# A change to a kernel

A Trainium2 kernel in raw Bass. Each change is traced through the code before it is run; then its result is given, and at the end why.

## The inputs

From the reference program:

~~~python
kernel_name = 'mk_gnn_preln_d4_gnn_r16_8eb32e'
~~~

The reference program's inputs, by name, type and shape:

~~~text
x: float32 [3125, 256]
src: int32 [103125]
dst: int32 [103125]
edge_type_64: int32 [103125]
edge_type_8: int32 [103125]
node_type_4: int32 [3125]
L0_gnn_k_linears: float32 [4, 256, 256]
L0_gnn_q_linears: float32 [4, 256, 256]
L0_gnn_v_linears: float32 [4, 256, 256]
L0_gnn_a_linears: float32 [4, 256, 256]
L0_gnn_relation_att: float32 [8, 4, 64, 64]
L0_gnn_relation_msg: float32 [8, 4, 64, 64]
L0_gnn_relation_pri: float32 [8, 4]
L0_gnn_skip: float32 [4]
L1_gnn_weight: float32 [256, 256]
L1_gnn_attn_l: float32 [4, 64]
L1_gnn_attn_r: float32 [4, 64]
L2_gnn_W_gc: float32 [256, 256]
L2_gnn_b_gc: float32 [256]
L2_gnn_W_res: float32 [256, 256]
L2_gnn_b_res: float32 [256]
L2_gnn_Wg: float32 [256, 64]
L2_gnn_bg: float32 [64]
L2_gnn_w1: float32 [64, 256, 512]
L2_gnn_b1: float32 [64, 512]
L2_gnn_w2: float32 [64, 512, 256]
L2_gnn_b2: float32 [64, 256]
L2_gnn_gamma: float32 [256]
L2_gnn_beta: float32 [256]
L3_gnn_query_emb: float32 [256]
L3_gnn_Wq: float32 [256, 256]
L3_gnn_bq: float32 [256]
L3_gnn_Wk: float32 [256, 256]
L3_gnn_bk: float32 [256]
L3_gnn_Wv: float32 [256, 256]
L3_gnn_bv: float32 [256]
L3_gnn_rel_w: float32 [64, 64]
L3_gnn_Wo: float32 [256, 256]
L3_gnn_bo: float32 [256]
L3_gnn_gamma: float32 [256]
L3_gnn_beta: float32 [256]
~~~

## The kernel

This version passes the check below. Parts that the changes do not touch are left out, as marked.

~~~python
import concourse.bass as bass
from concourse import mybir
from contextlib import ExitStack, contextmanager
F32, BF16, I32, U32 = mybir.dt.float32, mybir.dt.bfloat16, mybir.dt.int32, mybir.dt.uint32
ALU, ACT, AX = mybir.AluOpType, mybir.ActivationFunctionType, mybir.AxisListType
P = 128
N, E, D = 3125, 103125, 256
H, DK = 4, 64
NT, R8, R64 = 4, 8, 64
NB = -(-N // P)
NBP = NB + 1
NP = NBP * P
G = 4
# ... lines 14 to 17 left out
BI = 4
NBT = NI // BI
QS = 4
# ... lines 21 to 31 left out
class Stage:
    def __init__(self, nc, name):
        self.nc, self.name, self.ctx, self.sems = nc, name, ExitStack(), []
    def sb(self, name, shape, dt=F32):
        return self.ctx.enter_context(self.nc.sbuf_tensor(f"{self.name}_{name}", shape, dt))
    def ps(self, name, shape, dt=F32):
        return self.ctx.enter_context(self.nc.psum_tensor(f"{self.name}_{name}", shape, dt))
    def sem(self, name):
        s = self.nc.alloc_semaphore(f"{self.name}_{name}")
        self.sems.append(s)
        return s
    def sems_of(self, name, k):
        return [self.sem(f"{name}{i}") for i in range(k)]
# ... lines 45 to 55 left out
def rows(t, start, count=P):
    return t[bass.ds(start, count), :]
# ... lines 58 to 91 left out
def layer0_nodes(nc, A, T, K):
    with Stage(nc, "l0n") as S:
# ... lines 94 to 163 left out
        x_in, x_used = S.sems_of("x_in", 2), S.sems_of("x_used", 2)
        var_ready, root_ready = S.sems_of("var_ready", 2), S.sems_of("root_ready", 2)
        h_ready, t_ps, turned_in = S.sems_of("h_ready", 2), S.sems_of("t_ps", 2), S.sem("turned_in")
        typ_in = S.sem("typ_in")
        hT_ready, qkv_ps, kv_ready = (S.sem(k) for k in ("hT_ready", "qkv_ps", "kv_ready"))
        q_split, turn = S.sems_of("q_split", 2), S.sem("turn")
        big_ps, big_out, tab_ready, tab_out = S.sem("big_ps"), S.sem("big_out"), S.sems_of("tab_ready", 2), S.sems_of("tab_out", 2)
# ... lines 171 to 174 left out
        x0_in, rec_in, stored, itf_in, mask_built, sig_done = (S.sem(k) for k in ("x0_in", "rec_in", "stored", "itf_in", "mask_built", "sig_done"))
# ... lines 176 to 183 left out
        def _(sp):
            def load_types(i, count=2 * P):
                at_least(sp, hT_ready, i)
                r = snap(sp, i * (2 * P))
                sp.dma_start(typ[:, :, :].rearrange("p u n -> p (u n)")[:, 0:count],
                             A["node_type_4"].rearrange("(o n) -> o n", o=1)[:, bass.ds(r, count)].to_broadcast([P, count])).then_inc(typ_in, 16)
# ... lines 190 to 208 left out
            def step(i, more, last=False):
# ... lines 210 to 212 left out
                for u in range(2):
# ... lines 214 to 216 left out
                    sp.sem_inc(turn, 1)
# ... lines 218 to 241 left out
        def _(pool):
# ... lines 243 to 269 left out
            for i in range(NI):
                e0 = pool.value_load(K["items"][0:1, 0, i:i + 1], min_val=0, max_val=E)
                pool.dma_start(K["recs"][:, i, :, :].rearrange("p g c -> p (g c)"),
                               T["rec"][bass.ds(e0, EW), :].rearrange("(p g) c -> p (g c)", g=G)).then_inc(recs_in, 16)
            pool.wait_ge(recs_in, 16 * (NI + 1))
        @block.vector
        def _(dve):
# ... lines 277 to 307 left out
            def block_counts():
# ... lines 309 to 313 left out
                dve.sem_inc(cnt_built, 1)
# ... lines 315 to 355 left out
            def item_rows():
# ... lines 357 to 372 left out
                dve.tensor_scalar(K["items"][0:1, 3, :], K["items"][0:1, 2, :], QS - 1, None, ALU.bitwise_and)
# ... lines 374 to 384 left out
            def onehots(k):
                at_least(dve, oh_used, k)
                c0 = snap(dve, k * (HS * HG))
                for c in range(HS):
                    for out, w, v in ((ohl, P, lof), (ohh, NBP, hif)):
                        last = dve.tensor_tensor(out[c].rearrange("p (g k) -> p g k", g=HG), K["iota"][0:EC, 0:w].unsqueeze(1).to_broadcast([EC, HG, w]),
                                                 v[:, bass.ds(c0 + c * HG, HG)].unsqueeze(2).to_broadcast([EC, HG, w]), ALU.is_equal)
                last.then_inc(oh_built, 1)
            def normal(i):
                for u in range(2):
# ... lines 395 to 397 left out
                    dve.sem_inc(h_ready[u], 1)
                    dve.sem_inc(x_used[u], 1)
# ... lines 400 to 407 left out
            def split(i):
                for u in range(2):
                    at_least(dve, tab_out[u], snap(dve, i * 32))
                    dve.wait_ge(kv_ready, snap(dve, i + 1))
# ... lines 412 to 442 left out
        def _(pe):
# ... lines 444 to 457 left out
            def step(i, more):
# ... lines 459 to 473 left out
                pe.wait_ge(kv_ready, n)
# ... lines 475 to 482 left out
            def block_offsets():
                pe.wait_ge(cnt_built, 1)
                pe.matmul(pOff[:, 0:1], cnt[:, 0:NBP], ones[0:EC, :], start=True, stop=True)
                pe.matmul(pOff[:, 1:2], cnt[:, 1:NBP + 1], ones[0:EC, :], start=True, stop=True).then_inc(off_ps, 1)
            def item_starts():
                pe.wait_ge(nit_built, 1)
                pe.matmul(pOff[:, 2:3], lower[:, :], nit[:, :], start=True, stop=True).then_inc(ist_ps, 1)
            def item_sums():
                pe.wait_ge(val_built, 1)
                for j in range(2):
                    last = pe.matmul(pVal[j], ones[0:NBP, :], val[:, j, :], start=True, stop=True)
                last.then_inc(val_ps, 1)
            def degrees(k):
                pe.wait_ge(oh_built, snap(pe, k + 1))
                for c in range(HS):
                    for g in range(HG):
                        last = pe.matmul(pDeg, ohl[c][:, g * P:(g + 1) * P], ohh[c][:, g * NBP:(g + 1) * NBP], start=False, stop=False)
                last.then_inc(oh_used, 1)
            turn_rows(0)
            pe.wait_ge(types_real, 1)
            pe.transpose(pOff_t, ntr[:, :], K["ident"][0:NB, 0:NB]).then_inc(types_ps, 1)
            pe.wait_ge(w_in, 48)
            step(0, True)
            block_offsets()
            item_starts()
            step(1, True)
            item_sums()
            pe.wait_ge(rows_built, 1)
            pe.matmul(pDeg, zb[:, :], zb[:, 0:NBP], start=True, stop=False)
            with pe.Fori(FIRST, STEPS - 1) as i:
                step(snap(pe, i + 0), True)
                degrees(snap(pe, i - FIRST))
            step(STEPS - 1, False)
            degrees(HK // HS - 1)
            pe.matmul(pDeg, zb[:, :], zb[:, 0:NBP], start=False, stop=True).then_inc(deg_ps, 1)
        @block.scalar
        def _(act):
            def roots(i):
                for u in range(2):
                    root(nc, act, mv[:, u, :], K["eps"], var_ready[u], root_ready[u], snap(act, i + 1))
            def turned(i):
                at_least(act, hT_ready, i)
                for u in range(2):
                    act.wait_ge(t_ps[u], snap(act, i + 1))
                    act.activation(hR[:, :, u, :], pT[u][:, 0:2, :], ACT.Relu).then_inc(turned_in, 1)
            def step(i, more):
                n = snap(act, i + 1)
                if more:
                    roots(n)
                for u in range(2):
                    at_least(act, q_split[u], i)
                act.wait_ge(qkv_ps, n)
                act.activation(qs[:, :, :].rearrange("p u n -> p (u n)"), pQ[:, :], ACT.Copy)
                act.activation(kv[:, :, :, :], pKV[:, :, :, :], ACT.Copy).then_inc(kv_ready, 1)
                if more:
                    turned(n)
                for u in range(2):
                    at_least(act, tab_out[u], snap(act, i * 32))
                    for c in range(8):
                        k, hd = c // 4, c % 4
                        act.wait_ge(big_ps, snap(act, i * 16 + (u * 8 + c + 1)))
                        act.activation(tab[:, u, :, k, hd * DK:(hd + 1) * DK], pB[c % 2][:, :, :], ACT.Copy).then_inc(big_out, 1)
                    act.wait_ge(big_out, snap(act, i * 16 + (u * 8 + 8)))
                    act.sem_inc(tab_ready[u], 1)
            act.dma_start(skip[:, :], A["L0_gnn_skip"].rearrange("(o t) -> o t", o=1).to_broadcast([P, NT])).then_inc(skip_in, 16)
            act.wait_ge(blank, 1)
            act.dma_start(nty[0:NB - 1, :], A["node_type_4"][0:(NB - 1) * P].rearrange("(b p) -> b p", p=P)).then_inc(nodes_in, 16)
            act.dma_start(nty[NB - 1:NB, 0:N - (NB - 1) * P], A["node_type_4"][(NB - 1) * P:N].rearrange("(o p) -> o p", o=1)).then_inc(nodes_in, 16)
            for t, a in ((src, A["src"]), (dst, A["dst"]), (t8, A["edge_type_8"]), (t64, A["edge_type_64"])):
                act.dma_start(t[:, :], a.rearrange("(p t) -> p t", p=EC)).then_inc(edges_in, 16)
            act.wait_ge(skip_in, 16)
            act.activation(sig[:, :], skip[:, :], ACT.Sigmoid).then_inc(sig_done, 1)
            act.wait_ge(consts, 1)
            roots(0)
            turned(0)
            run_ahead(act, STEPS, step)
            act.wait_ge(deg_clip, 1)
            act.activation(dego[:, :], dego[:, :], ACT.Sqrt).then_inc(deg_root, 1)
def attention_items(nc, name, table, ridx, q, agg, T, K, rel=None):
    with Stage(nc, name) as S:
# ... lines 563 to 573 stand in the diff
        fl = S.sb("fl", [BI * G * H, P], BF16)
        flT = S.sb("flT", [P, BI * G, 2, H], BF16)
        crow = S.sb("crow", [1, BI * G, 2, H], BF16)
        oneb = S.sb("oneb", [1, P], BF16)
        cand = S.sb("cand", [P, BI, G, H])
        ch = S.sb("ch", [P, H, BI + 1])
        mxb = S.sb("mxb", [P, 2, H, BI + 1], BF16)
        df = S.sb("df", [P, 2, H, BI])
        fac = S.sb("fac", [P, 2, H, BI])
        z = S.sb("z", [P, BI * G * H])
        w = S.sb("w", [P, 2, BI, G, H])
        ohf = S.sb("ohf", [P, 2, G, P])
        vw = S.sb("vw", [P, VS, G, H, HV])
        part = S.sb("part", [P, H, HV])
        acc = S.sb("acc", [P, BI, H, HV])
        pQE = [S.ps(f"pQE{j}", [P, G, D]) for j in range(2)]
        pA = [S.ps(f"pA{j}", [P, 512]) for j in range(2)]
        pC = S.ps("pC", [P, 512])
        pD = S.ps("pD", [P, 512])
        pS = pC[0:BI * G * H, 0:P]
        pM = pC[:, 128:256].rearrange("p (i g k h) -> p i g k h", i=BI, g=G, k=2)
        pSh = pC[:, 256:320].rearrange("p (k h) -> p k h", k=BI * G)
# ... lines 596 to 608 stand in the diff
            etb = S.sb("etb", [P, NI * G], BF16)
            pidi = S.sb("pidi", [P, 1], I32)
            pT = [pD[:, :].bitcast(BF16).rearrange("p (c k) -> p c k", c=8), pA[0][:, :].bitcast(BF16).rearrange("p (c k) -> p c k", c=8)]
            dlf_done, rows_bf, rows_ps, rows_T, rows_out, pen_in, pen_d, pen_set = (
                S.sem(k) for k in ("dlf_done", "rows_bf", "rows_ps", "rows_T", "rows_out", "pen_in", "pen_d", "pen_set"))
        else:
            relw = S.sb("relw", [R64, 3, DK], BF16)
            erow = S.sb("erow", [R64, BI * G * P], BF16)
            ohrT = S.sb("ohrT", [R64, 2, BI * G, P], BF16)
            erow_in = S.sem("erow_in")
        LAST = NI * G - 7 * P
        block = S.block()
        def live(m):
            return 0 <= m < NBT
        @block.sync
        def _(sp):
            if first:
                sp.wait_ge(rows_T, 1)
                sp.dma_start(T["drow"][0:7 * P, :].rearrange("(c k) p -> k c p", k=P), dT[:, 0, 0:7, :]).then_inc(rows_out, 16)
                sp.dma_start(T["drow"][7 * P:NI * G, :], dT[0:LAST, 0, 7, :]).then_inc(rows_out, 16)
                sp.wait_ge(rows_T, 2)
                sp.dma_start(T["erow"][0:7 * P, :].rearrange("(c k) p -> k c p", k=P), dT[:, 1, 0:7, :]).then_inc(rows_out, 16)
                sp.dma_start(T["erow"][7 * P:NI * G, :], dT[0:LAST, 1, 7, :]).then_inc(rows_out, 16)
                sp.wait_ge(rows_out, 64)
            else:
                sp.dma_start(relw[:, :, :].rearrange("p j d -> p (j d)"), rel[:, :]).then_inc(relw_in, 16)
            def load_rows(m):
                if m >= 2:
                    sp.wait_ge(ohT_ready, m - 1)
                sp.dma_start(drow[:, m % 2, :], T["drow"].rearrange("(o m k) p -> o m (k p)", o=1, m=NBT)[:, m, :].to_broadcast([P, BI * G * P])).then_inc(drow_in[m % 2], 16)
                if not first:
                    if m >= 1:
                        sp.wait_ge(ohrT_ready, m)
# ... lines 642 to 650 stand in the diff
                sp.wait_ge(item_done, n + 1)
                sp.dma_start(agg[bass.ds(b0, P), :], acc[:, n % BI, :, :].rearrange("p h c -> p (h c)"), cond=ends).then_inc(stored[n % BI], 16)
            load_rows(0)
            load_queries(0)
            if first:
                for h in range(H):
                    sp.dma_start(K["pen"][bass.ds(h, BI * G, H), :, 1:P + 1], T["drow"].rearrange("(m k) p -> k m p", k=BI * G)).then_inc(pen_in, 16)
            load_rows(1)
            for n in range(1, NI + 12):
                if n < NI:
                    if n % BI == 0 and n // BI + 1 < NBT:
                        load_rows(n // BI + 1)
                    load_queries(n)
                if n >= 12:
                    store(n - 12)
            for u in range(BI):
                sp.wait_ge(stored[u], 16 * (NI // BI))
        @block.gpsimd
        def _(pool):
            pool.memset(crow[:, :, 0, :], 0.0)
            pool.memset(crow[:, :, 1, :], BIG)
            pool.memset(oneb[:, :], 1.0)
            pool.memset(ch[:, :, 0:1], -BIG)
            pool.memset(acc[:, BI - 1, :, :], 0.0)
            if first:
                pool.memset(K["pen"][:, :, 0:1], -BIG)
                pool.memset(K["pn"][:, :, :, 0:1], -BIG)
                pool.iota(pidi[:, :], pattern=[[0, 1]], base=0, channel_multiplier=1)
            pool.drain().then_inc(consts, 1)
            for n in range(NI):
                if n >= SK:
                    pool.wait_ge(vwa_ready, n - SK + 1)
                    pool.wait_ge(vwd_ready, n - SK + 1)
# ... lines 684 to 689 stand in the diff
            if first:
                recf = K["recs"][:, :, :, :].bitcast(F32)
                dve.tensor_tensor(dlf, recf[:, :, :, 2], K["itf"][:, :, 0:1].to_broadcast([P, NI, G]), ALU.subtract).then_inc(dlf_done, 1)
                dve.tensor_copy(etb[:, :], recf[:, :, :, 3].rearrange("p i g -> p (i g)"))
                dve.wait_ge(dlf_done, 1)
                dve.tensor_scalar(K["dlb"][:, :, :], dlf, -1.0, float(P), ALU.max, ALU.min).then_inc(rows_bf, 1)
                dve.tensor_copy(K["pidx"][:, :], pidi[:, :])
                itp = K["itf"][:, :, 2].rearrange("p (m j) -> p m j", j=BI)
                for h in range(H):
                    dve.tensor_copy(K["pn"][:, :, h, 1:BI + 1], itp)
                dve.drain().then_inc(prelude_done, 1)
                dve.wait_ge(prelude_done, 1)
            def onehots(m):
                if m >= 2:
                    dve.wait_ge(ohf_ready, BI * (m - 1))
                    dve.wait_ge(m_ps, m - 1)
                dve.tensor_tensor(oh[:, m % 2, :, :], K["iotab"][:, :].unsqueeze(1).to_broadcast([P, BI * G, P]),
                                  K["dlb"][:, BI * m:BI * m + BI, :].rearrange("p i g -> p (i g)").unsqueeze(2).to_broadcast([P, BI * G, P]),
                                  ALU.is_equal).then_inc(oh_ready, 1)
            def turned_onehots(m):
                dve.wait_ge(drow_in[m % 2], 16 * (m // 2 + 1))
                if m >= 2:
                    dve.wait_ge(qe_ps, BI * (m - 1))
                    dve.wait_ge(sh_ps, m - 1)
                dve.tensor_scalar(ohT[:, m % 2, :, :].rearrange("p k e -> p (k e)"), drow[:, m % 2, :], K["pidx"][:, 0:1], None, ALU.is_equal).then_inc(ohT_ready, 1)
                if not first:
                    dve.wait_ge(erow_in, 16 * (m + 1))
                    dve.tensor_scalar(ohrT[:, m % 2, :, :].rearrange("p k e -> p (k e)"), erow[:, :], K["pidx"][0:R64, 0:1], None, ALU.is_equal).then_inc(ohrT_ready, 1)
            def keys(n):
                dve.wait_ge(kv_ready[n % SK], 16 * G * (n // SK + 1))
                dve.wait_ge(qe_ps, n + 1)
                if not first:
                    key = kv[:, n % SK, :, 0:D].rearrange("p g (h d) -> p g h d", h=H)
                    dve.tensor_tensor(key, key, pR.unsqueeze(2).to_broadcast([P, G, H, DK]), ALU.add).then_inc(key_done, 1)
            def products(n):
                if not first:
                    dve.wait_ge(key_done, n + 1)
                dve.tensor_tensor(prod[:, n % 2, :, :], pQE[n % 2][:, :, :], kv[:, n % SK, :, 0:D], ALU.mult).then_inc(prod_done, 1)
            def scores(n):
                m, j = n // BI, n % BI
                dve.wait_ge(prod_done, n + 1)
                dve.tensor_reduce(sc[:, m % 2, G * H * j:G * H * (j + 1)], prod[:, n % 2, :, :].rearrange("p g (h d) -> p (g h) d", h=H), AX.X, ALU.add).then_inc(sc_ready, 1)
            def run_max(m):
                dve.wait_ge(s_ps, m + 1)
                if first and m == 0:
                    dve.wait_ge(pen_set, 1)
                dve.tensor_tensor_scan(run[:, :], K["pen"][:, m, 0:P], pS, 0.0, ALU.add, ALU.max).then_inc(run_done, 1)
            def run_ends(m):
                dve.wait_ge(run_done, m + 1)
                if m >= 1:
                    dve.wait_ge(fl_ps, m)
                dve.scalar_tensor_tensor(out=fl[:, :], in0=K["pen"][:, m, 1:P + 1], scalar=0.0, in1=run[:, :], op0=ALU.is_lt, op1=ALU.mult).then_inc(fl_ready, 1)
            def candidates(m):
                dve.wait_ge(m_ps, m + 1)
                dve.tensor_copy(cand[:, :, :, :], pM[:, :, :, 1, :])
                dve.drain()
                dve.tensor_tensor(cand[:, :, :, :], pM[:, :, :, 0, :], cand[:, :, :, :], ALU.subtract).then_inc(cand_done, 1)
                if m >= 1:
                    dve.tensor_copy(ch[:, :, 0], mxb[:, (m - 1) % 2, :, BI])
            def block_max(m):
                dve.wait_ge(cand_done, m + 1)
                dve.tensor_reduce(ch[:, :, 1:BI + 1].rearrange("p h i -> p i h"), cand[:, :, :, :].rearrange("p i g h -> p i h g"), AX.X, ALU.max).then_inc(ch_done, 1)
            def node_max(m):
                dve.wait_ge(ch_done, m + 1)
                dve.tensor_tensor_scan(mxb[:, m % 2, :, :].rearrange("p h i -> p (h i)"), K["pn"][:, m, :, :].rearrange("p h i -> p (h i)"),
                                       ch[:, :, :].rearrange("p h i -> p (h i)"), 0.0, ALU.add, ALU.max).then_inc(mx_ready, 1)
            def drop(m):
                dve.wait_ge(mx_ready, m + 1)
                dve.tensor_tensor(df[:, m % 2, :, :], mxb[:, m % 2, :, 0:BI], mxb[:, m % 2, :, 1:BI + 1], ALU.subtract).then_inc(d1_done, 1)
            def drop_new(m):
                dve.wait_ge(d1_done, m + 1)
                dve.scalar_tensor_tensor(out=df[:, m % 2, :, :], in0=K["pn"][:, m, :, 1:BI + 1], scalar=2.0, in1=df[:, m % 2, :, :], op0=ALU.mult, op1=ALU.add).then_inc(df_ready, 1)
            def shifted(m):
                dve.wait_ge(sh_ps, m + 1)
                if m >= 1:
                    dve.wait_ge(w_ready, m)
                dve.tensor_tensor(z[:, :], sc[:, m % 2, :], pSh.rearrange("p k h -> p (k h)"), ALU.subtract).then_inc(z_ready, 1)
            def weigh(n):
                m, j, v = n // BI, n % BI, n % VS
                dve.wait_ge(w_ready, m + 1)
                if n >= VS:
                    dve.wait_ge(a_ps, n - VS + 1)
                dve.tensor_copy(vw[:, v, :, :, DK], w[:, m % 2, j, :, :])
                dve.tensor_tensor(vw[:, v, AW:G, :, 0:DK], kv[:, n % SK, AW:G, D:2 * D].rearrange("p g (h d) -> p g h d", h=H),
                                  w[:, m % 2, j, AW:G, :].unsqueeze(3).to_broadcast([P, G - AW, H, DK]), ALU.mult).then_inc(vwd_ready, 1)
            def rescale(n):
                m, j = n // BI, n % BI
                dve.wait_ge(fac_ready, m + 1)
                if n:
                    dve.wait_ge(item_done, n)
                dve.tensor_tensor(part[:, :, :], acc[:, (n - 1) % BI, :, :], fac[:, m % 2, :, j].unsqueeze(2).to_broadcast([P, H, HV]), ALU.mult).then_inc(part_done, 1)
            def merge(n):
                dve.wait_ge(part_done, n + 1)
                dve.wait_ge(a_ps, n + 1)
                if n >= BI:
                    dve.wait_ge(stored[n % BI], 16 * (n // BI))
                dve.tensor_tensor(acc[:, n % BI, :, :], part[:, :, :], pA[n % 2][:, 0:H * HV].rearrange("p (h c) -> p h c", h=H), ALU.add).then_inc(item_done, 1)
            turned_onehots(0)
            for t in range(-BI, NI + BI):
                m, j = divmod(t, BI)
                n, r, x = t + BI, t - 3, t - 1
                if first and t == -2:
                    dve.wait_ge(pen_in, 16 * H)
                    dve.tensor_tensor(K["pen"][:, :, 1:P], K["pen"][:, :, 1:P], K["pen"][:, :, 2:P + 1], ALU.subtract).then_inc(pen_d, 1)
                    dve.wait_ge(pen_d, 1)
                    dve.tensor_scalar(K["pen"][:, :, 1:P], K["pen"][:, :, 1:P], 0.0, -BIG, ALU.is_lt, ALU.mult)
                    dve.memset(K["pen"][:, :, P:P + 1], -BIG)
                    dve.drain().then_inc(pen_set, 1)
                if live(m) and j == 1:
                    candidates(m)
                    block_max(m)
                if 0 <= r < NI:
                    rescale(r)
                if live(m) and j == 1:
                    node_max(m)
                if n < NI:
                    keys(n)
                    products(n)
                if live(m) and j == 0:
                    run_max(m)
                if live(m) and j == 1:
                    drop(m)
                if 0 <= r < NI:
                    merge(r)
                if live(m) and j == 0:
                    run_ends(m)
                if live(m) and j == 1:
                    shifted(m)
                    drop_new(m)
                if n < NI:
                    scores(n)
                if j == 2 and m + 2 < NBT:
                    turned_onehots(m + 2)
                if j == 3 and m + 1 < NBT:
                    onehots(m + 1)
                if 0 <= x < NI:
                    weigh(x)
        @block.tensor
        def _(pe):
            pe.wait_ge(consts, 1)
            if first:
                pe.wait_ge(rows_bf, 1)
                for c in range(8):
                    k = P if c < 7 else LAST
                    last = pe.transpose(pT[0][0:k, c, :], K["dlb"][:, :, :].rearrange("p i g -> p (i g)")[:, c * P:c * P + k], K["identb"][:, :])
                last.then_inc(rows_ps, 1)
                for c in range(8):
                    k = P if c < 7 else LAST
                    last = pe.transpose(pT[1][0:k, c, :], etb[:, c * P:c * P + k], K["identb"][:, :])
                last.then_inc(rows_ps, 1)
                pe.wait_ge(rows_T, 2)
            else:
                pe.wait_ge(relw_in, 16)
# ... lines 843 to 854 stand in the diff
                        pe.wait_ge(key_done, n)
                    for g in range(G):
                        for i in range(3):
                            last = pe.matmul(pR[:, g, :], ohrT[:, m % 2, G * j + g, :], relw[:, i, :], start=(i == 0), stop=(i == 2))
                last.then_inc(qe_ps, 1)
            def turn_scores(m):
                pe.wait_ge(sc_ready, BI * (m + 1))
                if m >= 1:
                    pe.wait_ge(run_done, m)
                pe.transpose(pS, sc[:, m % 2, :], K["ident"][:, :]).then_inc(s_ps, 1)
            def turn_ends(m):
                pe.wait_ge(fl_ready, m + 1)
                if m >= 1:
                    pe.wait_ge(flT_ready, m)
                pe.transpose(pFL[:, 0, :, :].rearrange("p c h -> p (c h)"), fl[:, :], K["identb"][0:BI * G * H, 0:BI * G * H])
                pe.transpose(pFL[:, 1, :, :].rearrange("p c h -> p (c h)"), K["pen"][:, m, 1:P + 1], K["identb"][0:BI * G * H, 0:BI * G * H]).then_inc(fl_ps, 1)
            def spread(m):
                pe.wait_ge(oh_ready, m + 1)
                if m >= 1:
                    pe.wait_ge(cand_done, m)
                pe.wait_ge(flT_ready, m + 1)
                pe.matmul(pM.rearrange("p i g k h -> p (i g k h)"), oneb[:, :], crow[:, :, :, :].rearrange("p c k h -> p (c k h)"), start=True, stop=False)
                for c in range(BI * G):
                    last = pe.matmul(pM[:, c // G, c % G, :, :].rearrange("p k h -> p (k h)"), oh[:, m % 2, c, :], flT[:, c, :, :].rearrange("p k h -> p (k h)"), start=False, stop=(c == BI * G - 1))
                last.then_inc(m_ps, 1)
            def shift(m):
                pe.wait_ge(mx_ready, m + 1)
                if m >= 1:
                    pe.wait_ge(z_ready, m)
                for c in range(BI * G):
                    last = pe.matmul(pSh[:, c, :], ohT[:, m % 2, c, :], mxb[:, m % 2, :, 1 + c // G], start=True, stop=True)
                last.then_inc(sh_ps, 1)
            def sums(n):
                v = n % VS
                pe.wait_ge(vwa_ready, n + 1)
                pe.wait_ge(vwd_ready, n + 1)
                if n >= 2:
                    pe.wait_ge(item_done, n - 1)
                for g in range(G):
                    last = pe.matmul(pA[n % 2][:, 0:H * HV], ohf[:, n % 2, g, :], vw[:, v, g, :, :].rearrange("p h c -> p (h c)"), start=(g == 0), stop=(g == G - 1))
                last.then_inc(a_ps, 1)
            queries(0)
            for t in range(-BI, NI + BI):
                m, j = divmod(t, BI)
                n = t + BI
                if live(m) and j == 0:
                    turn_scores(m)
                if live(m) and j == 1:
                    shift(m)
                if n + 1 < NI:
                    queries(n + 1)
                if live(m) and j == 0:
                    turn_ends(m)
                    spread(m)
                if 0 <= t - 2 < NI:
                    sums(t - 2)
        @block.scalar
        def _(act):
            if first:
                act.wait_ge(rows_ps, 1)
                act.activation(dT[:, 0, 0:7, :], pT[0][:, 0:7, :], ACT.Copy)
                act.activation(dT[0:LAST, 0, 7, :], pT[0][0:LAST, 7, :], ACT.Copy).then_inc(rows_T, 1)
                act.wait_ge(rows_ps, 2)
                act.activation(dT[:, 1, 0:7, :], pT[1][:, 0:7, :], ACT.Copy)
                act.activation(dT[0:LAST, 1, 7, :], pT[1][0:LAST, 7, :], ACT.Copy).then_inc(rows_T, 1)
            def widen(n):
                m, j = n // BI, n % BI
                act.wait_ge(oh_ready, m + 1)
                if n >= 2:
                    act.wait_ge(a_ps, n - 1)
                act.activation(ohf[:, n % 2, :, :], oh[:, m % 2, G * j:G * j + G, :], ACT.Copy).then_inc(ohf_ready, 1)
            def weigh(n, g0, g1):
                m, j, v = n // BI, n % BI, n % VS
                act.wait_ge(w_ready, m + 1)
                if n >= VS:
                    act.wait_ge(a_ps, n - VS + 1)
                for g in range(g0, g1):
                    for h in range(H):
                        last = act.activation(vw[:, v, g, h, 0:DK], kv[:, n % SK, g, D + h * DK:D + (h + 1) * DK], ACT.Copy, scale=w[:, m % 2, j, g, h:h + 1])
                if g1 == AW:
# ... lines 935 to 961 left out
def layer12_nodes(nc, A, T, K, M):
    WX = D + 2 * H
    with Stage(nc, "l12n") as S:
# ... lines 965 to 999 left out
        x_in, ag_in, g_in = S.sems_of("x_in", NA), S.sems_of("ag_in", NA), S.sems_of("g_in", NG)
        t_ps, aT_ready, o_ps, x1_ready, var_ready, root_ready, h_ready, h_ps, hT_ready, x_ps, tb_ready = (
            S.sem(k) for k in ("t_ps", "aT_ready", "o_ps", "x1_ready", "var_ready", "root_ready", "h_ready", "h_ps", "hT_ready", "x_ps", "tb_ready"))
        tb_out = S.sems_of("tb_out", TB)
        z_ready, e_ready, var2_ready, root2_ready, x2_ready, n_ready, hs_ready, stored = (
            S.sem(k) for k in ("z_ready", "e_ready", "var2_ready", "root2_ready", "x2_ready", "n_ready", "hs_ready", "stored"))
        hs_out = S.sems_of("hs_out", 2)
# ... lines 1007 to 1010 left out
        def _(sp):
# ... lines 1012 to 1021 left out
            for j, (a, b) in enumerate(zip(GT, GT[1:])):
                sp.wait_ge(x2_ready, j + 1)
                sp.dma_start(chunk("x2", a, b), x[:, a:b, :]).then_inc(stored, 16)
                sp.wait_ge(hs_ready, j + 1)
                sp.dma_start(chunk("table2", a, b), hs[:, j % 2, 0:b - a, :]).then_inc(hs_out[j % 2], 16)
            sp.wait_ge(stored, 16 * NG)
# ... lines 1028 to 1030 left out
        def _(pool):
# ... lines 1032 to 1034 left out
            for t in range(NBP):
                j = t // GW
                pool.indirect_dma_start(gd[:, t, :], None, T["table1"][:, :], bass.IndirectOffsetOnAxis(ap=di[:, t:t + 1], axis=0)).then_inc(g_in[j], 16)
                pool.indirect_dma_start(gs[:, t, :], None, T["tablel"][:, :], bass.IndirectOffsetOnAxis(ap=si[:, t:t + 1], axis=0)).then_inc(g_in[j], 16)
# ... lines 1039 to 1182 left out
        def _(act):
# ... lines 1184 to 1186 left out
            with nc.allow_non_contiguous_dma(reason="the ends of the first 3328 edges, once"):
# ... lines 1188 to 1235 left out
def sum_items(nc, name, table, A, T, K, M):
    with Stage(nc, name) as S:
# ... lines 1238 to 1246 left out
        many = lambda k: S.sems_of(k, SL)
# ... lines 1248 to 1253 left out
        def _(pool):
# ... lines 1255 to 1259 left out
            for i in range(NI):
# ... lines 1261 to 1263 left out
                for g in range(G):
                    pool.indirect_dma_start(row[:, s, g, 0:D], None, table[:, :],
                                            bass.IndirectOffsetOnAxis(ap=idx[:, i, g:g + 1], axis=0)).then_inc(row_ready[s], 16)
# ... lines 1267 to 1308 left out
        def _(act):
            for i in range(NI):
# ... lines 1311 to 1315 left out
                last = act.activation(all_agg[:, bass.ds(b, 1), :].rearrange("p b c -> p (b c)"), acc[:, s, :], ACT.Copy)
# ... lines 1317 to 1329 left out
def route(nc, A, T, K, M):
    with Stage(nc, "gate") as S:
# ... lines 1332 to 1348 left out
        before = S.sb("before", [P, P], BF16)
# ... lines 1350 to 1359 left out
        to = S.sb("to", [P, NBP, 2], I32)
# ... lines 1361 to 1384 left out
        def _(pool):
# ... lines 1386 to 1395 left out
            for t in range(NBP):
                for k in range(2):
                    pool.indirect_dma_start(T["xslot"][:, :], bass.IndirectOffsetOnAxis(ap=to[:, t, k:k + 1], axis=0), xx[:, t, :], None).then_inc(sent, 16)
# ... lines 1399 to 1592 left out
def experts(nc, A, T, K):
    with Stage(nc, "exp") as S:
        HC = HID // P
        U = 8
# ... lines 1597 to 1609 left out
        w_in, stored = S.sems_of("w_in", U), S.sems_of("stored", U)
# ... lines 1611 to 1616 left out
        def _(sp):
            sp.wait_ge(zeroed, 1)
            sp.dma_start(T["yslot"][SLOTS:SLOTS + P, :], zero[:, :]).then_inc(dump, 16)
            def load(i, u):
                e = sp.value_load(K["tiles"][0:1, 0, bass.ds(i * U + u, 1)], min_val=0, max_val=EX - 1)
                live = sp.value_load(K["tiles"][0:1, 1, bass.ds(i * U + u, 1)], min_val=0, max_val=1)
                need(sp, y_ready, i - 1, u)
                sp.sem_inc(turn, 1)
                sp.dma_start(w1[:, u, :, :], A["L2_gnn_w1"][bass.ds(e, 1), :, :].rearrange("e (p c) n -> p (e c) n", c=2), cond=live).then_inc(w_in[u], 16)
                sp.dma_start(w2[:, u, :, :], A["L2_gnn_w2"][bass.ds(e, 1), :, :].rearrange("e (c p) n -> p (e c) n", p=P), cond=live).then_inc(w_in[u], 16)
                sp.dma_start(x[:, u, :], rows(T["xslot"], snap(sp, (i * U + u) * P)), cond=live).then_inc(w_in[u], 16)
                sp.dma_start(b1[:, u, :], A["L2_gnn_b1"][bass.ds(e, 1), :].rearrange("e (m p) -> (e m) p", p=P)).then_inc(w_in[u], 16)
                sp.dma_start(b2[:, u, :], A["L2_gnn_b2"][bass.ds(e, 1), :].to_broadcast([P, D]), cond=live).then_inc(w_in[u], 16)
            for u in range(U):
                load(0, u)
            def step(i):
                for u in range(U):
                    r = snap(sp, (i * U + u) * P)
                    need(sp, y_ready, i, u)
                    sp.sem_inc(turn, 1)
                    sp.dma_start(rows(T["yslot"], r), y[:, u, :]).then_inc(stored[u], 16)
# ... lines 1638 to 1644 left out
            for u in range(U):
                sp.wait_ge(stored[u], 16 * (NTILE // U))
# ... lines 1647 to 1650 left out
        def _(pe):
            def turn_rows(i, u):
                pe.wait_ge(w_in[u], snap(pe, (i + 1) * 80))
                need(pe, xT_ready, *((i, u - 2) if u >= 2 else (i - 1, u + U - 2)))
                for c in range(2):
                    pe.transpose(pX[u % 2][:, c, :], x[:, u, bass.ds(c, P, 2)], K["ident"][:, :])
# ... lines 1657 to 1692 left out
        def _(dve):
# ... lines 1694 to 1698 left out
            def result(i, u):
                at_least(dve, stored[u], snap(dve, i * 16))
# ... lines 1701 to 1711 left out
def combine(nc, A, T, K, M):
    with Stage(nc, "comb") as S:
        U = 4
# ... lines 1715 to 1728 left out
        y_in = S.sems_of("y_in", U)
# ... lines 1730 to 1749 left out
        def _(pool):
            for t in range(NBP):
                if t >= U:
                    pool.wait_ge(y_done, t - U + 1)
                for k in range(2):
                    pool.indirect_dma_start(ya[:, t % U, k, :], None, T["yslot"][:, :], bass.IndirectOffsetOnAxis(ap=K["slot"][:, t, k:k + 1], axis=0)).then_inc(y_in[t % U], 16)
        @block.vector
        def _(dve):
            dve.wait_ge(c_in, 32)
            dve.tensor_reduce(va[:, :], K["mask"][:, :, 0, :], AX.X, ALU.add).then_inc(va_ready, 1)
            def first(t):
# ... lines 1761 to 1770 left out
            for t in range(NBP):
                first(t)
# ... lines 1773 to 1823 left out
def layer3_nodes(nc, A, T, K, M):
    with Stage(nc, "l3n") as S:
# ... lines 1826 to 1848 left out
        var_ready, root_ready, hp_ready, h_ready, en_ready, e_ps, eT_ready, q_ps, kv_ready, first_ready, q_split = (
            S.sem(k) for k in ("var_ready", "root_ready", "hp_ready", "h_ready", "en_ready", "e_ps", "eT_ready", "q_ps", "kv_ready", "first_ready", "q_split"))
        q_out, kv_out = S.sems_of("q_out", R), S.sems_of("kv_out", R)
# ... lines 1852 to 1857 left out
        def _(sp):
# ... lines 1859 to 1861 left out
            for t in range(NBP):
                sp.wait_ge(kv_ready, t + 1)
# ... lines 1864 to 1942 left out
        def _(pe):
# ... lines 1944 to 1950 left out
            def projected(t):
                pe.wait_ge(eT_ready, t + 1)
                if t >= 2:
                    pe.wait_ge(kv_ready, t - 1)
# ... lines 1955 to 1969 left out
        def _(act):
# ... lines 1971 to 1982 left out
            def stored(t):
# ... lines 1984 to 1988 left out
                act.activation(kv[:, t % R, :, :].rearrange("p k n -> p (k n)"), pK[t % 2][:, :], ACT.Copy).then_inc(kv_ready, 1)
            rooted(0)
            rooted(1)
            for t in range(NBP + 1):
# ... lines 1993 to 1998 left out
                if t:
                    stored(t - 1)
def output(nc, A, T, K, out):
    with Stage(nc, "fin") as S:
# ... lines 2003 to 2021 left out
        ag_in, v_in, h_in, x_in = (S.sems_of(k, NC) for k in ("ag_in", "v_in", "h_in", "x_in"))
        none_ready, v_masked, x_shifted, a_ready, a_ps, aT_ready, o_ps, o_used, var_ready, root_ready, y_ready, stored = (
            S.sem(k) for k in ("none_ready", "v_masked", "x_shifted", "a_ready", "a_ps", "aT_ready", "o_ps", "o_used", "var_ready", "root_ready", "y_ready", "stored"))
# ... lines 2025 to 2030 left out
        def _(sp):
# ... lines 2032 to 2036 left out
            for j, (c0, c1) in enumerate(zip(CT, CT[1:])):
                sp.wait_ge(y_ready, j + 1)
                full = min(c1, LAST)
                sp.dma_start(out[c0 * P:full * P, :].rearrange("(b p) c -> p b c", p=P), h[:, c0:full, :]).then_inc(stored, 16)
            sp.dma_start(out[LAST * P:N, :], h[0:N - LAST * P, LAST, :]).then_inc(stored, 16)
            sp.wait_ge(stored, 16 * (NC + 1))
# ... lines 2043 to 2159 left out
        sb = lambda name, shape, dt=F32: ctx.enter_context(nc.sbuf_tensor(f"k_{name}", shape, dt))
# ... lines 2161 to 2203 left out
~~~

## The check

Each version is built for the chip and then run in the instruction-level simulator with its race detector on. The run must end, and the outputs must be finite and agree with the reference within bounds. A version can fail by a data race, a semaphore race, a deadlock, NaN or inf, wrong values, a read of memory that it has not written, or a refusal by the build. The simulator fills memory that was never written with NaN and refuses most reads of bytes that still belong to an earlier tile.

## Change 1, to the kernel above

~~~diff
--- before.py
+++ after.py
@@ -563,11 +563,14 @@
         SK = 10
         VS = 3
         first = rel is None
+        QL = 2 * QS if first else QS
+        LEAD = 3
+        QPARTS = 3 if first else 1
         kv = S.sb("kv", [P, SK, G, 2 * D])
         oh = S.sb("oh", [P, 2, BI * G, P], BF16)
         ohT = S.sb("ohT", [P, 2, BI * G, P], BF16)
         drow = S.sb("drow", [P, 2, BI * G * P], BF16)
-        qb = S.sb("qb", [P, QS, 3, D], BF16)
+        qb = S.sb("qb", [P, QL, 3, D], BF16)
         prod = S.sb("prod", [P, 2, G, D])
         sc = S.sb("sc", [P, 2, BI * G * H])
         run = S.sb("run", [BI * G * H, P])
@@ -596,13 +599,14 @@
         pFL = pC[:, 320:384].bitcast(BF16).rearrange("p (k c h) -> p k c h", k=2, c=BI * G)
         pR = pD[:, 0:G * DK].rearrange("p (g d) -> p g d", g=G)
         consts, prelude_done, relw_in = S.sem("consts"), S.sem("prelude_done"), S.sem("relw_in")
-        kv_ready, q_in, drow_in, stored = S.sems_of("kv_ready", SK), S.sems_of("q_in", QS), S.sems_of("drow_in", 2), S.sems_of("stored", BI)
+        kv_ready, q_in, drow_in, stored = S.sems_of("kv_ready", SK), S.sems_of("q_in", QL), S.sems_of("drow_in", 2), S.sems_of("stored", BI)
         oh_ready, ohT_ready, qe_ps, prod_done, sc_ready = (S.sem(k) for k in ("oh_ready", "ohT_ready", "qe_ps", "prod_done", "sc_ready"))
         s_ps, run_done, fl_ready, fl_ps, flT_ready, m_ps = (S.sem(k) for k in ("s_ps", "run_done", "fl_ready", "fl_ps", "flT_ready", "m_ps"))
         cand_done, ch_done, mx_ready, d1_done, df_ready = (S.sem(k) for k in ("cand_done", "ch_done", "mx_ready", "d1_done", "df_ready"))
         sh_ps, z_ready, fac_ready, w_ready, ohf_ready = (S.sem(k) for k in ("sh_ps", "z_ready", "fac_ready", "w_ready", "ohf_ready"))
         vwa_ready, vwd_ready, a_ps, part_done, item_done = (S.sem(k) for k in ("vwa_ready", "vwd_ready", "a_ps", "part_done", "item_done"))
         key_done, ohrT_ready = S.sem("key_done"), S.sem("ohrT_ready")
+        asked = S.sem("asked")
         if first:
             dT = S.sb("dT", [P, 2, 8, P], BF16)
             dlf = K["dlf"][:, :, :]
@@ -642,9 +646,15 @@
                     sp.dma_start(erow[:, :], T["erow"].rearrange("(o m k) p -> o m (k p)", o=1, m=NBT)[:, m, :].to_broadcast([R64, BI * G * P])).then_inc(erow_in, 16)
             def load_queries(n):
                 b0 = sp.value_load(K["items"][0:1, 1, n:n + 1], min_val=0, max_val=NB * P)
-                if n >= QS:
-                    sp.wait_ge(qe_ps, n - QS + 1)
-                sp.dma_start(qb[:, n % QS, :, :].rearrange("p j n -> p (j n)"), q[bass.ds(b0, P), :]).then_inc(q_in[n % QS], 16)
+                if n >= QL:
+                    sp.wait_ge(qe_ps, n - QL + 1)
+                if not first:
+                    sp.dma_start(qb[:, n % QL, :, :].rearrange("p j n -> p (j n)"), q[bass.ds(b0, P), :]).then_inc(q_in[n % QL], 16)
+                    return
+                for i in range(QPARTS):
+                    if n >= QL:
+                        sp.wait_ge(asked, QPARTS * (n - LEAD) + i + 1)
+                    sp.dma_start(qb[:, n % QL, i, :], q[bass.ds(b0, P), i * D:(i + 1) * D]).then_inc(q_in[n % QL], 16)
             def store(n):
                 b0 = sp.value_load(K["items"][0:1, 1, n:n + 1], min_val=0, max_val=NB * P)
                 ends = sp.value_load(K["items"][0:1, 5, n:n + 1], min_val=0, max_val=1)
@@ -684,6 +694,8 @@
                 for g in range(G):
                     pool.indirect_dma_start(kv[:, n % SK, g, :], None, table[:, :],
                                             bass.IndirectOffsetOnAxis(ap=K["recs"][:, n, g, ridx:ridx + 1], axis=0)).then_inc(kv_ready[n % SK], 16)
+                    if g < QPARTS and first:
+                        pool.sem_inc(asked, 1)
         @block.vector
         def _(dve):
             dve.wait_ge(consts, 1)
@@ -843,12 +855,12 @@
             def queries(n):
                 m, j = n // BI, n % BI
                 pe.wait_ge(ohT_ready, m + 1)
-                pe.wait_ge(q_in[n % QS], 16 * (n // QS + 1))
+                pe.wait_ge(q_in[n % QL], 16 * QPARTS * (n // QL + 1))
                 if n >= 2:
                     pe.wait_ge(prod_done, n - 1)
                 for g in range(G):
                     for i in range(3):
-                        last = pe.matmul(pQE[n % 2][:, g, :], ohT[:, m % 2, G * j + g, :], qb[:, n % QS, i, :], start=(i == 0), stop=(i == 2))
+                        last = pe.matmul(pQE[n % 2][:, g, :], ohT[:, m % 2, G * j + g, :], qb[:, n % QL, i, :], start=(i == 0), stop=(i == 2))
                 if not first:
                     pe.wait_ge(ohrT_ready, m + 1)
                     if n >= 1:
~~~

### Trace

1. The diff, hunk by hunk.
- Constants: QL = 8 when `first`, else QS = 4; LEAD = 3; QPARTS = 3 when `first`, else 1. `qb` gets QL slots.
- Semaphores: `q_in` becomes QL semaphores, and `asked` is new.
- `load_queries(n)`: slot n % QL and a wait on `qe_ps`. When `first`, three DMAs of D columns each follow, and from n = 8 each has a wait on `asked`.
- Pool gathers: `pool.sem_inc(asked, 1)` after g = 0, 1, 2 when `first`.
- PE `queries`: wait value `16 * QPARTS * (n // QL + 1)` and slot n % QL.

2. Space. A slot of `qb` is 3 x 256 x 2 = 1536 bytes, so the `first` stage grows by 6144 bytes to 12288. K's tensors are left out, but the other branch of the same function bounds the total, because that branch keeps its old size. The common tensors other than `qb` are equal in both. `first` adds 12288 (`qb`), 4096 (`dT`), NI x 8 for `etb` and 4 (`pidi`). LAST = NI*4 - 896 is a partition count of at most 128, so NI <= 256 and `etb` is at most 2048: 18436 in all. The other branch adds 6144 (`qb`), 384 (`relw`), 4096 (`erow`) and 2 x 16 x 128 x 2 = 8192 (`ohrT`): 18816. The grown stage stays below a stage that already fits, given K's tensors held through both; the margin of 380 bytes covers padding of the 4-byte `pidi`.

3. Semaphore count for `first`: 3 + (10 + 8 + 2 + 4) + 5 + 6 + 5 + 5 + 5 + 2 + 1 + 8 = 64. The Trainium skill's overview gives 256 per core, and each `Stage` keeps its own list. Growth here is five.

4. Do the three DMAs write the bytes that the PE reads? The old copy put q row columns 0..767 into `qb[:, slot, :, :]` flattened as (j n), so part j holds columns 256j..256j+255. The new one puts `q[bass.ds(b0, P), i * D:(i + 1) * D]` into `qb[:, n % QL, i, :]`, shape [128, 256] on both sides, bf16 on both. The last dimension is contiguous on both, with 512-byte runs. The matmul reads `qb[:, n % QL, i, :]` for i = 0..2. All three parts are written under that name.

5. Can the PE read before all parts have landed? For n = 0 it waits `q_in[0]` >= 48, and three DMAs give 3 x 16 = 48. For n = 8 it waits 96, for n = 100 (slot 4, n // 8 = 12) 624, and further DMAs never reach that slot early if step 6 holds. For the other branch the value is 16 * (n // 4 + 1), as before. The Trainium skill's DMA page warns that several DMAs in flight on one semaphore make an intermediate value meaningless. Here the wait is for the sum of everything outstanding on the slot, so no partial count can meet it.

6. Can DMAs of round k+1 raise `q_in` or overwrite a slot while round k is in use? `load_queries(8)` first runs `sp.wait_ge(qe_ps, 1)`. That increment sits on the last matmul of `queries(0)`, which itself came after the wait for 48. For n = 100 the wait is 93, meaning `queries(92)` has completed, and 92 % 8 = 4 is the same slot. The wait stands before the loop over i, so it covers all three DMAs. The TensorE page says matmuls complete in program order, so the other reads of that slot are done too. Write after read, write after write and the semaphore value are all ordered.

7. Is the register b0 valid for all three? `value_load` gives one value per call and nothing reloads it between the DMAs; the three are issued from the same queue.

8. `asked` values. Pool issues item k, gathers g = 0..3, and raises `asked` to 3k+1, 3k+2, 3k+3. SP at n, part i, waits 3(n-3)+i+1, the increment after gather g = i of item n-3. At n = 8 it is 16, 17, 18, from item 5. At the last, n = NI-1, it is at most 3(NI-3), below the final 3*NI. `if g < QPARTS and first` gives no increment in the other branch, where SP returns before any wait on it. Only one engine increments, in program order, and nothing is cleared in the loop. Is the increment a completion signal for the gather? It is a sequencer instruction and the PSUM page says such an increment does not signal completion. No reader takes data on its strength: the query bytes depend on `q_in`, the reuse of their slot on `qe_ps`, and the gathered bytes on `kv_ready`. It only paces SP.

9. Deadlock through `asked`? SP at n needs Pool to have passed item n-3, which for n-3 >= 10 waits `vwa_ready` and `vwd_ready` >= n-12, that is `weigh(n-13)`. On DVE this runs at t = n-12. Up to there DVE needs `keys(n-8)`, so `queries(n-8)`, whose load SP issued long ago. It also needs `merge(n-15)`, which waits for `store(n-19)`; SP has issued `store(n-13)` before `load_queries(n)`. `store(n-13)` waits `item_done` n-12, from `merge(n-13)` at t = n-10, which needs `keys(n-6)` and a query already loaded. No ring closes.

10. From the PE side: `queries(n)` is called at t = n-5, before `sums(n-7)`. It waits for load n, hence for `weigh(n-13)`, which needs `a_ps` for item n-16, from `sums(n-16)` at t = n-14. The PE has passed that point nine trips earlier. ACT's loop is partly left out; its printed `weigh` needs `w_ready` and `a_ps`, and its printed `widen` needs `oh_ready` and `a_ps`, of items behind n-13+4, so the printed lines leave slack.

11. Row loads: `load_rows(M)` comes at n = 4M-4 and waits `ohT_ready` M-1, raised by DVE at t = 4M-14, which needs `keys(4M-10)`. Queries to 4M-5 are loaded. Start: at n = 8 Pool needs only `consts`-side work already in its own queue, since items 0..9 have no waits. It reaches item 5 freely.

12. The stage's end: the last nine increments of `asked` have no waiter. They are in Pool's program before its end of block, on the sequencer itself; the clearing code is left out. `asked` is registered through `S.sem`, like all others.

13. Weighing. The riskiest new access is the three-part write into slot n % 8 against the PE's earlier reads; `sp.wait_ge(qe_ps, n - QL + 1)` closes it, and the 48-per-round count closes the read side. The pacing semaphore has slack in every direction printed. The forecast is that the version passes; what remains is the left-out clearing code and ACT's loop.

Verdict before the run: it passes the check (chance of passing: 91 in 100).

### Result

The version passed the check. It also gave the right result on a Trainium2 chip.

## Why change 1 passed

A near version failed with a semaphore race:

~~~text
SemaphoreRace: SP (I-92371) waits for semaphore $108 l0e_kv_ready5 >= 16, which can be met by Pool (I-18094) (incremented it to 16) and also by Pool (I-18103) (incremented it to 64): on hardware the wait may pass after either.
~~~

From that version to this one:

~~~diff
--- before.py
+++ after.py
@@ -607,4 +607,5 @@
         vwa_ready, vwd_ready, a_ps, part_done, item_done = (S.sem(k) for k in ("vwa_ready", "vwd_ready", "a_ps", "part_done", "item_done"))
         key_done, ohrT_ready = S.sem("key_done"), S.sem("ohrT_ready")
+        asked = S.sem("asked")
         if first:
             dT = S.sb("dT", [P, 2, 8, P], BF16)
@@ -653,5 +654,5 @@
                 for i in range(QPARTS):
                     if n >= QL:
-                        sp.wait_ge(kv_ready[(n - LEAD) % SK], 16 * (G * ((n - LEAD) // SK) + i + 1))
+                        sp.wait_ge(asked, QPARTS * (n - LEAD) + i + 1)
                     sp.dma_start(qb[:, n % QL, i, :], q[bass.ds(b0, P), i * D:(i + 1) * D]).then_inc(q_in[n % QL], 16)
             def store(n):
@@ -694,4 +695,6 @@
                     pool.indirect_dma_start(kv[:, n % SK, g, :], None, table[:, :],
                                             bass.IndirectOffsetOnAxis(ap=K["recs"][:, n, g, ridx:ridx + 1], axis=0)).then_inc(kv_ready[n % SK], 16)
+                    if g < QPARTS and first:
+                        pool.sem_inc(asked, 1)
         @block.vector
         def _(dve):
~~~

The place most easily broken is the pacing wait in `load_queries`, where SP follows the Pool gathers. The near version waited on `kv_ready[(n - LEAD) % SK]` for `16 * (G * ((n - LEAD) // SK) + i + 1)`. Four gathers of one item raise that semaphore by 16 each, to 64. At n = 8, i = 0 the wait is `kv_ready[5]` >= 16, which fits the message: `l0e_kv_ready5 >= 16`, met by an increment to 16 or by one to 64. The gathers are separate DMAs in flight together, so any of the four may supply the first 16. The Trainium skill's DMA page says the same: with DMAs in flight sharing one semaphore, only the full sum shows that a given one has landed.

The passing version waits on `asked`, raised only by `pool.sem_inc(asked, 1)` in Pool's program order, so each value has one increment that reaches it. `asked` does not say the gather landed, and nothing relies on that. The slot's reuse rests on `sp.wait_ge(qe_ps, n - QL + 1)`. The PE's wait `16 * QPARTS * (n // QL + 1)` asks for all three parts, 48 a round, so sharing `q_in` among them is sound.

The deciding rule comes from the message and the DMA page.

The trace in hindsight. The forecast was right. Steps 5, 6 and 8 decided it: the full sum on `q_in`, the reuse wait on `qe_ps`, and the single ordered source of `asked`.

Step 12 says that "the last nine increments of `asked` have no waiter", and that is true. The last wait, at n = NI-1 and i = 2, is for 3(NI-4)+3 = 3(NI-3), the total is 3·NI, so nine are left over, in agreement with step 8's "at most 3(NI-3)". 

Steps 9, 10, 12 and 13 rested partly on left-out lines (ACT's loop, the clearing code), and step 2 on K's unprinted tensors. The result settles those doubts: it built, ended and gave right values, on the chip too.

To carry over. When a wait is added to pace one queue by another's DMAs, check whether its value is a partial sum of several DMAs in flight on that semaphore; a separate count raised in the issuing engine's program order has one source per value, but proves issue only, so the data must be guarded elsewhere.
